# A change to a kernel

A Trainium2 kernel in raw Bass. Each change is traced through the code before it is run; then its result is given, and at the end why.

## The inputs

From the reference program:

~~~python
kernel_name = 'mk_adaln_ffn_d1_seqx_r8_1971d6'
~~~

The reference program's inputs, by name, type and shape:

~~~text
x: float32 [32, 128, 128]
fside_BxS_0: float32 [32, 128]
itok_BxSxS_0_4: int32 [32, 128, 128]
fside_BxSxS_0: float32 [32, 128, 128]
cond_2048: float32 [32, 256]
mask_BxS_ff1: float32 [32, 128]
mask_BxS_ff0: float32 [32, 128]
L0_cond_init_mem: float32 [1, 128]
L0_cond_w_qin: float32 [128, 128]
L0_cond_b_qin: float32 [128]
L0_cond_w_pl: float32 [128, 128]
L0_cond_b_pl: float32 [128]
L0_cond_w_pc: float32 [128, 128]
L0_cond_b_pc: float32 [128]
L0_cond_w_q: float32 [128, 384]
L0_cond_b_q: float32 [128]
L0_cond_w_k: float32 [128, 384]
L0_cond_b_k: float32 [128]
L0_cond_w_v: float32 [128, 384]
L0_cond_b_v: float32 [128]
L0_cond_w_pk: float32 [128, 128]
L0_cond_b_pk: float32 [128]
L0_cond_w_pv: float32 [128, 128]
L0_cond_b_pv: float32 [128]
L0_cond_w_mu: float32 [128, 256]
L0_cond_b_mu: float32 [128]
L0_cond_w_cb: float32 [128, 256]
L0_cond_b_cb: float32 [128]
L0_ffn_in_proj_w: float32 [384, 128]
L0_ffn_in_proj_b: float32 [384]
L0_ffn_out_proj_w: float32 [128, 128]
L0_ffn_out_proj_b: float32 [128]
L0_ffn_ln1_g: float32 [128]
L0_ffn_ln1_b: float32 [128]
L0_ffn_ln2_g: float32 [128]
L0_ffn_ln2_b: float32 [128]
L0_ffn_w_group: float32 [128, 4]
L0_ffn_b_group: float32 [4]
L0_ffn_w_expert: float32 [4, 128, 2]
L0_ffn_b_expert: float32 [4, 2]
L0_ffn_w1: float32 [8, 128, 256]
L0_ffn_b1: float32 [8, 256]
L0_ffn_w2: float32 [8, 256, 128]
L0_ffn_b2: float32 [8, 128]
~~~

## The kernel

This version passes the check below. Parts that the changes do not touch are left out, as marked.

~~~python
from contextlib import ExitStack
import numpy as np
import concourse.bass as bass
from concourse import mybir
F32 = mybir.dt.float32
BF16 = mybir.dt.bfloat16
I32 = mybir.dt.int32
ALU = mybir.AluOpType
ACT = mybir.ActivationFunctionType
AX_X = mybir.AxisListType.X
B, N, D = 32, 128, 128
TOK = B * N
GB = 4
G = B // GB
GT = GB * N
T_ITER = 4
TYPES = 4
ALPHA = 0.2
BIG = float(2.0 ** 53)
NPART = 3
QK = 2 * TYPES
WCOLS = {}
def _columns():
    at = 0
    for name, n in (("bias", 24), ("fside", B), ("qin", D), ("qt", T_ITER * D), ("pk", D), ("pv", D),
                    ("w1t", TYPES), ("w2t", TYPES), ("wk", 3 * D), ("wq", 3 * D), ("v", 3 * D), ("pl", D), ("pc", D),
                    ("mu", 2 * D), ("cb", 2 * D), ("wi", 3 * D), ("wo", D), ("gate", D)):
        WCOLS[name] = (at, at + n)
        at += n
    return at
NW = _columns()
BIAS = {n: i for i, n in enumerate(("qin", "pl", "pc", "q", "k", "mu", "cb", "pk", "pv", "qt0", "qt1", "qt2",
                                    "qt3", "init", "iq", "ik", "ln1g", "ln1b"))}
NW_FIRST = WCOLS["wk"][0]
RCOLS = {"iv": (0, 128), "bo": (128, 256), "ln1g": (256, 384), "ln1b": (384, 512), "ln2g": (512, 640),
         "ln2b": (640, 768), "gate": (768, 780), "bv": (780, 908)}
NR = 908
HEADS = 16
HD = D // HEADS
VW = HD + 1
VWIN = 56
VROW = 192
EXPERTS, FF = 8, 256
GROUPS_E = 4
REGION = TOK + N
ROW = 260
TILES = TOK // N + EXPERTS - 1
SLOTS = TILES + 1
RING = 8
DUMMY = EXPERTS * REGION
W1ROW = FF + FF // 128
FAR = 1 << 20
EPS = 1e-5
CCOLS = {"ident": (0, 128), "ones": (128, 256), "kmask": (256, 260), "qind": (260, 264), "isq": (264, 268),
         "isk": (268, 272), "hmask": (272, 288), "pref": (288, 292), "iota": (292, 300), "base": (300, 308),
         "half": (308, 312), "before": (312, 440), "start": (440, 472), "upto": (472, 536), "tile": (536, 576),
         "regionT": (576, 584)}
NC = 584
WORK = 16000
def shape_constants():
    c = np.zeros((128, NC), np.float32)
    c[:, 0:128] = np.eye(128)
    c[:, 128:256] = 1.0
    for row in range(128):
        b, r = divmod(row, 32)
        part, j = divmod(r, QK)
        if part >= NPART:
            continue
        if j < TYPES:
            c[row, 260 + j] = 1.0
            c[row, 264 + b] = 1.0
        else:
            c[row, 256 + j - TYPES] = 1.0
            c[row, 268 + b] = 1.0
    for p in range(128):
        c[p, 272 + p // HD] = 1.0
    c[:, 288:292] = np.arange(GROUPS_E, 0, -1)
    c[:, 292:300] = np.arange(EXPERTS) - EXPERTS
    c[:, 300:308] = np.arange(EXPERTS) * REGION
    c[:, 308:312] = -0.5
    c[:, 312:440] = np.triu(np.ones((128, 128)), 1)
    c[:, 440:472] = np.arange(32) * N
    c[:, 472:536] = np.tril(np.ones((8, 8))).reshape(-1)
    c[:, 536:576] = np.arange(40)
    c[:, 576:584] = REGION
    return c
def build(nc, x, xT, adj, mask, weights, rowvecs, consts, ids, w1, w2, b2, out):
    sorted_rows = nc.dram_tensor("sorted_rows", (DUMMY + N, ROW), F32, kind="Internal").ap()
    with ExitStack() as ctx:
        def sb(name, shape, dt=F32):
            return ctx.enter_context(nc.sbuf_tensor(name, shape, dt))
        def sem(name):
            return ctx.enter_context(nc.semaphore(name))
# ... lines 94 to 100 left out
        room_v = sb("room_v", [128, 2 * TOK])
        room_w = sb("room_w", [128, WORK])
        penalty = room_p[:, :].bitcast(BF16).rearrange("p (b i m) -> p b i m", b=B, i=TYPES)
        pl_t = room_v[:, 0:TOK]
        adj_s = ctx_t[:, :].bitcast(I32)
        vx = room_v[:, TOK:2 * TOK].rearrange("p (b d) -> p b d", b=B)
        k_m = [room_p[:, :].rearrange("p (h n) -> p h n", h=HEADS),
               room_v[:, :].rearrange("p (h n) -> p h n", h=HEADS)]
        used = {"a": 0, "b": 0, "c": 0}
        rooms = {"a": (room_w, WORK), "b": (room_w, WORK), "c": (room_p, 2 * TOK)}
        def carve(phase, shape, dt=F32):
            n = int(np.prod(shape[1:]))
            words = n if dt != BF16 else n // 2
            room, size = rooms[phase]
            ap = room[:, used[phase]:used[phase] + words]
            used[phase] += words
            assert used[phase] <= size, (phase, used[phase])
            if dt != F32:
                ap = ap.bitcast(dt)
            names = "abcde"[:len(shape) - 1]
            return ap.rearrange(f"p ({' '.join(names)}) -> p {' '.join(names)}", **dict(zip(names, shape[1:])))
        def A(*shape, dt=F32):
            return carve("a", shape, dt)
        def Bf(*shape, dt=F32):
            return carve("b", shape, dt)
        def Cf(*shape, dt=F32):
            return carve("c", shape, dt)
        mask_b = A(128, TOK)
        qkx = A(128, B, T_ITER, QK)
        w_v = A(128, 2, GB, 2, D + QK)
        ck_w2 = A(128, T_ITER * B, TYPES)
        bk_w2 = A(128, T_ITER * B * TYPES)
        key_fold = A(128, 3, T_ITER, B, TYPES)
        kbias = A(128, T_ITER, B, TYPES)
        shared = used["a"]
        w_x = A(128, B, D + TYPES + T_ITER * TYPES)
        used["a"] = shared
        plpc = A(128, 2, GT)
        v_s = A(128, 2, GB, D)
        logit = A(128, GB, N)
        leaky = A(128, GB, N)
        expo = A(128, GB, N)
        prob = A(128, GB, N)
        prob_t = A(128, GB, N)
        msg_s = A(128, GT)
        ctx_raw = A(128, GT)
        t_rhs = sb("t_rhs", [128, TYPES, N], BF16)
        t_lhs = sb("t_lhs", [128, GB, N], BF16)
        q_base = sb("q_base", [128, B])
        elu_z = sb("elu_z", [128, B])
        elu_n = sb("elu_n", [128, B])
        elu_e = sb("elu_e", [128, B])
        elu_s = sb("elu_s", [128, B])
        cmd = sb("cmd", [128, T_ITER, B])
        ck = sb("ck", [128, T_ITER * B])
        cv = sb("cv", [128, T_ITER, B])
        bq_w1 = sb("bq_w1", [128, TYPES])
        query_fold = sb("query_fold", [128, 3, TYPES])
        qbias = sb("qbias", [128, TYPES])
        qk = sb("qk", [128, GB, QK])
        res1 = sb("res1", [128, GB, QK])
        parts = sb("parts", [128, GB, 32], BF16)
        sel_s = sb("sel_s", [128, N], BF16)
        neg_top = sb("neg_top", [128, GB])
        shift = sb("shift", [128, GB])
        total = sb("total", [128, GB])
        inv = sb("inv", [128, GB])
        xc_s = Bf(128, 2, GT)
        q_s = Bf(128, 2, GT)
        k_s = Bf(128, GT)
        v_a = Bf(128, 2, GB, VROW)
        ex = Bf(128, 2, 4, N)
        ex_t = Bf(128, 2, 4, N)
# ... lines 174 to 249 left out
        def W(name, c=0, n=D):
            a = WCOLS[name][0] + c * D
            return w[:, a:a + n]
        def bias(name):
            a = WCOLS["bias"][0] + BIAS[name]
            return w[:, a:a + 1]
        def C(name):
            a, b = CCOLS[name]
            return cst[:, a:b]
        def R(name):
            a, b = RCOLS[name]
            return rowv[:, a:b]
        def bank(name, shape, dt=F32):
            return ctx.enter_context(nc.psum_tensor(name, shape, dt))
        PC = bank("PC", [128, GT])
        V = bank("V", [128, GB, 256])
        T0 = bank("T0", [128, TYPES, N])
        T1 = bank("T1", [128, TYPES, N])
        PT = bank("PT", [128, GB, N])
        M = bank("M", [128, GB, N])
        U = bank("U", [128, GT])
        TB = [T0, T1]
        SEL = PT[:, 0, 0:N // 2].bitcast(BF16)
        SB = [T0, T1]
        PB = [PT, M]
        OB = [PC[:, :].rearrange("p (h d) -> p h d", h=4), U[:, :].rearrange("p (h d) -> p h d", h=4)]
        X0 = V[:, 0:2, :].rearrange("p a c -> p (a c)")
        X1 = V[:, 2:4, :].rearrange("p a c -> p (a c)")
        XT = [T0[:, 0, :], T1[:, 0, :]]
        HT = [PC[:, 0:FF], U[:, 0:FF]]
        YB = [X0[:, 0:D], X1[:, 0:D]]
# ... lines 281 to 299 left out
        def S(name):
            if name not in sems:
                sems[name] = sem(name)
            return sems[name]
        STEPS = T_ITER * G
        UNITS = GB * HEADS // 4
        def groups(eng, body):
            body(0, 0, False, True)
            with eng.Fori(0, (G - 2) // 2) as pair:
                body(2 * pair + 1, 1, True, True)
                body(2 * pair + 2, 0, True, True)
            body(G - 1, 1, True, False)
        def tiles(eng, slot_of):
            for k in range(RING):
                slot_of(k, k)
            with eng.Fori(1, SLOTS // RING) as lap:
                for r in range(RING):
                    slot_of(RING * lap + r, r)
            for k in range(SLOTS, SLOTS + LAST):
                slot_of(k, k % RING)
        def tile_turn(k, r):
            return 2 * (k - r) + 16
        ROUTE = 23
        TOP_LINK, DIFF_LINK, HOT_LINK, SLOT_LINK = 1, 11, 13, 21
        LAST = 6
        def rounds(eng, step):
            with eng.Fori(0, T_ITER - 1) as t:
                for g in range(G):
                    step(t, g, True, True)
            for g in range(G):
                s = (T_ITER - 1) * G + g
                step(T_ITER - 1, g, s + 1 < STEPS, s + 2 < STEPS)
        def after(t, g, k):
            return t + (g + k) // G, (g + k) % G
        def vx_out(copy, eng, read, pair):
            eng.wait_ge(vx_mm, pair + 1)
            bs = slice(2 * pair, 2 * pair + 2)
            vb = V[:, 2 * (pair % 2):2 * (pair % 2) + 2, :]
            copy(vx[:, bs, :], vb[:, :, 0:D])
            copy(qkx[:, bs, :, 0:TYPES], vb[:, :, D:D + TYPES].unsqueeze(2).broadcast_to([128, 2, T_ITER, TYPES]))
            copy(qkx[:, bs, :, TYPES:QK], vb[:, :, D + TYPES:D + TYPES * (1 + T_ITER)]
                 .rearrange("p b (t i) -> p b t i", i=TYPES)).then_inc(read, 1)
        block = ctx.enter_context(nc.Block())
        @block.sync
        def _(sp):
# ... lines 345 to 352 left out
            x_rows = x.rearrange("b n d -> n b d")
            sp.wait_ge(S("u_out"), STEPS + 1)
            sp.dma_start(rows[:, :, D:2 * D], x_rows[:, 0:GB, :]).then_inc(S("in_rows"), 16)
            with sp.Fori(1, G) as g:
# ... lines 357 to 371 left out
            def load_tile(k, r):
                at = sp.value_load(row_i[0:1, bass.ds(k, 1)], min_val=0, max_val=DUMMY)
                sp.dma_start(tile_s[:, r, :], sorted_rows[bass.ds(at, N), :]).then_inc(S(f"in_tile{r}"), 16)
# ... lines 375 to 385 left out
        def _(pool):
# ... lines 387 to 398 left out
            def key_columns(t, g):
                pool.tensor_copy(w_v[:, g % 2, :, :, D + TYPES:D + QK],
                                 key_fold[:, 1:3, bass.ds(t, 1), g * GB:(g + 1) * GB, :]
                                 .rearrange("p c t b i -> p (t b) c i")).then_inc(wv_ready, 1)
# ... lines 403 to 405 left out
            for g in range(G):
                pool.wait_ge(vx_act, g + 1)
                pool.wait_ge(vx_dve, g + 1)
                bs = slice(g * GB, (g + 1) * GB)
                pool.tensor_tensor(vx[:, bs, :], vx[:, bs, :], R("bv").unsqueeze(1).broadcast_to([128, GB, D]), ALU.add)\
                    .then_inc(S("vx_ready"), 1)
            pool.wait_ge(v_done, 1)
            key_columns(0, 2)
            def masked_context(s, t, g):
                pool.wait_ge(S("u_out"), s + 2)
                cols = slice(g * GT, (g + 1) * GT)
                pool.tensor_tensor(ctx_t[:, cols], ctx_raw[:, :], mask_b[:, cols], ALU.mult).then_inc(ctx_done, 1)
            def step(t, g, front, ahead):
                s = t * G + g
                last_round = isinstance(t, int) and t == T_ITER - 1
                if not (last_round and s + 3 >= STEPS):
                    pool.wait_ge(v_done, s + 2)
                    key_columns(*after(t, g, 3))
                if not last_round:
                    masked_context(s, t, g)
            rounds(pool, step)
            pool.wait_ge(ctx_done, STEPS)
            pool.memset(v_a[:, :, :, :], 0.0).then_inc(S("va_zero"), 1)
            pool.wait_ge(S("va_zero"), 1)
# ... lines 430 to 432 left out
            def norm1_power(p):
                pool.wait_ge(S("var_ready"), p + 1)
                pool.tensor_tensor(rstd[:, :], ve[:, :], C("half"), ALU.pow).then_inc(S("rstd_ready"), 1)
            def rows_x1(p):
                pool.wait_ge(S("xn_ready"), p + 1)
                bc = lambda n: R(n).unsqueeze(1).broadcast_to([128, GB, D])
                pool.tensor_tensor(x1_g[:, :, :], xn[:, :, :], bc("ln1g"), ALU.mult).then_inc(S("x1g_ready"), 1)
                pool.wait_ge(S("x1g_ready"), p + 1)
                pool.wait_ge(S("in_rows"), 16 * (p + 1))
                pool.tensor_tensor(rows[:, :, 0:D], x1_g[:, :, :], bc("ln1b"), ALU.add).then_inc(S("row_x1"), 1)
                pool.tensor_copy(rows[:, :, 2 * D + 1:2 * D + 2].bitcast(I32),
                                 id_s[:, bass.ds(p * GB, GB)].unsqueeze(2)).then_inc(S("row_x1"), 1)
            def scatter(p):
                pool.wait_ge(S("route_chain"), p * ROUTE + SLOT_LINK)
                pool.wait_ge(S("row_x1"), 2 * (p + 1)).then_inc(S("passed"), 1)
                for b in range(GB):
                    pool.indirect_dma_start(sorted_rows, bass.IndirectOffsetOnAxis(ap=slot_i[:, b:b + 1], axis=0),
                                            rows[:, b, :], None, bounds_check=DUMMY - 1, oob_is_err=False)\
                        .then_inc(S("scattered"), 16)
            def mask_heads(g, par):
                pool.wait_ge(S("key_ready"), g + 1)
                for h in (4, 5, 6, 7, 12, 13, 14, 15):
                    pool.tensor_tensor(k_m[par][:, h, :], k_s[:, :], C("hmask")[:, h:h + 1].broadcast_to([128, GT]),
                                       ALU.mult).then_inc(S("km_pool"), 1)
            def body(g, par, prev, nxt):
                if prev:
                    norm1_power(g - 1)
                    rows_x1(g - 1)
                if nxt:
                    mask_heads(g + 1, 1 - par)
                if prev:
                    scatter(g - 1)
            mask_heads(0, 0)
            pool.wait_ge(S("u_out"), STEPS + 1)
            pool.memset(pad_row[:, :], 0.0).then_inc(S("pad_ready"), 1)
            pool.wait_ge(S("pad_ready"), 1)
# ... lines 469 to 475 left out
            def slot_of(k, r):
                static = isinstance(k, int)
                if not (static and (k < 3 or k - 3 >= SLOTS)):
                    t, rr = k - 3, (r - 3) % RING
# ... lines 480 to 497 left out
        def _(pe):
# ... lines 499 to 503 left out
            for t in range(T_ITER):
                mm = pe.matmul(M[:, t, 0:B], W("qt", t), q_base[:, :], start=True, stop=True)
            mm.then_inc(cmd_mm, 1)
            pe.wait_ge(cmd_ready, T_ITER)
            cmds = cmd[:, :, :].rearrange("p t b -> p (t b)")
# ... lines 509 to 516 left out
            for c in range(3):
                mm = pe.matmul(U[:, TYPES * c:TYPES * (c + 1)], W("wq", c),
                               w[:, WCOLS["w1t"][0]:WCOLS["w1t"][1]], start=True, stop=True)
            mm.then_inc(qfold_mm, 1)
            pe.wait_ge(in_c, 16)
            pe.wait_ge(ck_ready, 1)
# ... lines 523 to 535 left out
            for b in range(B):
                if b % 2 == 0 and b >= GB:
                    pe.wait_ge(vx_act if b % GB == 0 else vx_dve, b // GB)
                mm = pe.matmul(V[:, b % GB, 0:D + TYPES * (1 + T_ITER)], x_t[:, b * N:(b + 1) * N], w_x[:, b, :],
                               start=True, stop=True)
                if b % 2:
                    mm.then_inc(vx_mm, 1)
            def pc(s, g):
                pe.wait_ge(ctx_done, s + 1)
                pe.wait_ge(plpc_done, s)
                pe.matmul(PC[:, :], W("pc"), ctx_t[:, g * GT:(g + 1) * GT], start=True, stop=True).then_inc(pc_done, 1)
            def v_context(s, g, b):
                pe.wait_ge(wv_ready, s + 1)
                pe.wait_ge(qk_done, s)
                pe.wait_ge(v_evac, s)
                pe.matmul(V[:, b, 0:D + QK], ctx_t[:, g * GT + b * N:g * GT + (b + 1) * N],
                          w_v[:, g % 2, b, 0, :], start=b % 2 == 0, stop=False)
            def v_product(s, g):
                pe.wait_ge(plpc_done, s + 1)
                for b in range(GB):
                    mm = pe.matmul(V[:, b, 0:D + QK], plpc[:, g % 2, b * N:(b + 1) * N],
                                   w_v[:, g % 2, b, 1, :], start=False, stop=b % 2 == 1)
                mm.then_inc(v_done, 1)
            def sel(s):
                pe.wait_ge(parts_done, s + 1)
                if not (isinstance(s, int) and s < 2):
                    pe.wait_ge(pt_evac, s - 1)
                pe.transpose(SEL, parts[:, :, :].rearrange("p b r -> p (b r)"), ident_h[:, :]).then_inc(sel_done, 1)
            def scores(s, g, bs):
                pe.wait_ge(ops_done, s + 1)
                for b in bs:
                    if b == GB // 2:
                        pe.wait_ge(S("lhs_done"), s + 1)
                    pe.wait_ge(red_done, s * GB + max(b - 1, 0))
                    bk = TB[b % 2][:, :, :].rearrange(flat)
                    pe.matmul(bk, ident_h[:, :], penalty[:, g * GB + b, :, :].rearrange("p i m -> p (i m)"),
                              start=True, stop=False)
                    pe.matmul(bk, t_lhs[:, b, :], t_rhs[:, :, :].rearrange("p i m -> p (i m)"),
                              start=False, stop=True).then_inc(t_done, 1)
            def turn(s):
                pe.wait_ge(prob_done, s + 1)
                pe.wait_ge(sel_copied, STEPS if isinstance(s, int) and s + 1 == STEPS else s + 2)
                for b in range(GB):
                    mm = pe.transpose(PT[:, b, :], prob[:, b, :], C("ident"))
                mm.then_inc(pt_done, 1)
            def message(s, g):
                pe.wait_ge(pt_evac, s + 1)
                pe.wait_ge(v_evac, s + 1)
                pe.wait_ge(msg_evac, s + 1)
                for b in range(GB):
                    mm = pe.matmul(M[:, b, :], v_s[:, g % 2, b, :], prob_t[:, b, :], start=True, stop=True)
                mm.then_inc(msg_done, 1)
            def update_context(s, g):
                pe.wait_ge(S("u_out"), s + 1)
                pe.matmul(U[:, :], W("mu", 0), ctx_t[:, g * GT:(g + 1) * GT], start=True, stop=False)
            def update_message(s, g):
                pe.wait_ge(msg_evac, s + 2)
                pe.matmul(U[:, :], W("mu", 1), msg_s[:, :], start=False, stop=True).then_inc(mu_done, 1)
            pe.wait_ge(qbias_ready, 1)
            pe.wait_ge(kbias_ready, 1)
            pc(0, 0)
            pe.wait_ge(S("wv_query"), 2)
            pe.wait_ge(vx_act, B // GB)
            pe.wait_ge(vx_dve, B // GB)
            for b in range(GB):
                v_context(0, 0, b)
            v_product(0, 0)
            pc(1, 1)
            pe.wait_ge(consts_ready, 2)
            sel(0)
            for b in range(GB):
                v_context(1, 1, b)
            v_product(1, 1)
            pe.wait_ge(pl_done, G)
            pe.wait_ge(pen_done, TYPES)
            scores(0, 0, range(GB))
            pe.wait_ge(sel_copied, 1)
            sel(1)
            def step(t, g, front, ahead):
                s, n, m = t * G + g, (g + 1) % G, (g + 2) % G
                if ahead:
                    pc(s + 2, m)
                update_context(s, g)
                if isinstance(t, int) and g == G - 1:
                    query(0, 0)
                    key(0, 0)
                if front:
                    scores(s + 1, n, (0, 1))
                turn(s)
                for h in range(2):
                    if ahead:
                        v_context(s + 2, m, 2 * h)
                        v_context(s + 2, m, 2 * h + 1)
                    if front:
                        scores(s + 1, n, (2 + h,))
                message(s, g)
                if ahead:
                    v_product(s + 2, m)
                if isinstance(t, int) and g == G - 2:
                    pe.wait_ge(qk_done, STEPS)
                    pe.wait_ge(v_evac, STEPS)
                    pe.wait_ge(S("u_out"), STEPS - G + 2)
                    cond(0, 0)
                    cond_rest(0)
                if isinstance(t, int) and g == G - 1:
                    value(0, 0)
                update_message(s, g)
                if ahead:
                    sel(s + 2)
            def cond(g, par):
                pe.matmul(X0, W("cb", 0), x_t[:, bass.ds(g * GT, GT)], start=True, stop=False)
            def cond_rest(g):
                pe.matmul(X0, W("cb", 1), ctx_t[:, bass.ds(g * GT, GT)], start=False, stop=True).then_inc(S("cond_mm"), 1)
            def query(g, par):
                pe.wait_ge(S("cond_ready"), g + 1)
                pe.matmul(X1, W("wi", 0), xc_s[:, par, :], start=True, stop=True).then_inc(S("query_mm"), 1)
            def key(g, par):
                pe.wait_ge(S("cond_ready"), g + 1)
                pe.matmul(X0, W("wi", 1), xc_s[:, par, :], start=True, stop=True).then_inc(S("key_mm"), 1)
            def value(g, par):
                pe.wait_ge(S("key_ready"), g + 1)
                for b in range(GB):
                    mm = pe.matmul(X0[:, b * N:(b + 1) * N], xc_s[:, par, b * N:(b + 1) * N], W("wi", 2),
                                   start=True, stop=True)
                mm.then_inc(S("value_mm"), 1)
            def head_scores(u, g, par, j):
                b, q = divmod(j, 4)
                pe.wait_ge(S("query_ready"), g + 1)
                if b == 0:
                    pe.wait_ge(S("km_dve") if q % 2 == 0 else S("km_pool"), 8 * g + 4 * (q // 2 + 1))
                if not (isinstance(u, int) and u < 2):
                    pe.wait_ge(S("ex_ready"), 4 * (u - 1))
                pe.matmul(SB[j % 2][:, :, :].rearrange(flat), q_s[:, par, b * N:(b + 1) * N],
                          k_m[par][:, 4 * q:4 * q + 4, b * N:(b + 1) * N], start=True, stop=True)\
                    .then_inc(S("scores_mm"), 1)
            def turn_exps(u, j):
                pe.wait_ge(S("ex_ready"), 4 * (u + 1))
                if not (isinstance(u, int) and u < 2):
                    pe.wait_ge(S("ext_ready"), u - 1)
                for h in range(4):
                    mm = pe.transpose(PB[j % 2][:, h, :], ex[:, j % 2, h, :], C("ident"))
                mm.then_inc(S("ext_mm"), 1)
            def weigh(u, g, par, j):
                b, q = divmod(j, 4)
                pe.wait_ge(S("ext_ready"), u + 1)
                pe.wait_ge(S("value_ready"), g + 1)
                if not (isinstance(u, int) and u < 2):
                    pe.wait_ge(S("o_ready"), u - 1)
                for h in range(4):
                    at = VW * (4 * q + h)
                    mm = pe.matmul(OB[j % 2][:, h, 0:VWIN], ex_t[:, j % 2, h, :], v_a[:, par, b, at:at + VWIN],
                                   start=True, stop=True)
                mm.then_inc(S("o_mm"), 1)
            def turn_heads(p):
                pe.wait_ge(S("on_ready"), p + 1)
                for b in range(GB):
                    mm = pe.transpose(X0[:, b * N:(b + 1) * N], o_n[:, b, :], C("ident"))
                mm.then_inc(S("ot_mm"), 1)
            def residual(p, par, b):
                pe.wait_ge(S("ot_ready"), p + 1)
                cols = slice(b * N, (b + 1) * N)
                pe.matmul(X1[:, cols], xc_s[:, par, cols], C("ident"), start=True, stop=False)
                pe.matmul(X1[:, cols], o_t[:, cols], W("wo"), start=False, stop=True).then_inc(S("h_mm"), 1)
            def turn_norm(p):
                pe.wait_ge(S("xn_ready"), p + 1)
                for b in range(GB):
                    mm = pe.transpose(X1[:, b * N:(b + 1) * N], xn[:, b, :], C("ident"))
                mm.then_inc(S("x1t_mm"), 1)
            def gate(p):
                pe.wait_ge(S("x1t_ready"), p + 1)
                for b in range(GB):
                    mm = pe.matmul(X0[:, b * N:b * N + 12], x1_t[:, b * N:(b + 1) * N], W("gate")[:, 0:12],
                                   start=True, stop=True)
                mm.then_inc(S("gate_mm"), 1)
            def rank(p):
                pe.wait_ge(S("route_chain"), p * ROUTE + HOT_LINK)
                pe.matmul(X1[:, 0:GB * EXPERTS], before_h[:, :], oh_h[:, :, :].rearrange("p b e -> p (b e)"),
                          start=True, stop=False)
                for b in range(GB - 1):
                    later = GB - 1 - b
                    pe.matmul(X1[:, (b + 1) * EXPERTS:GB * EXPERTS].rearrange("p (b e) -> p b e", b=later),
                              ones_h[:, :], oh_h[:, b, :].unsqueeze(1).broadcast_to([128, later, EXPERTS]),
                              start=False, stop=False)
                pe.matmul(X1[:, 0:GB * EXPERTS].rearrange("p (b e) -> p b e", b=GB), ones_h[:, :],
                          cs_h[:, :].unsqueeze(1).broadcast_to([128, GB, EXPERTS]), start=False, stop=True)\
                    .then_inc(S("rank_mm"), 1)
            rounds(pe, step)
            pe.wait_ge(S("u_out"), STEPS + 1)
            pe.wait_ge(S("halves_ready"), 2)
            head_scores(0, 0, 0, 0)
# ... lines 726 to 777 left out
            def slot_of(k, r):
                i = r % 2
                static = isinstance(k, int)
                if not (static and k >= SLOTS):
                    pe.wait_ge(S(f"in_tile{r}"), tile_turn(k, r))
# ... lines 783 to 785 left out
                if not (static and (k < 2 or k - 2 >= SLOTS)):
# ... lines 787 to 790 left out
                    for f in range(2):
                        mm = pe.matmul(HT[i][:, f * N:(f + 1) * N], w1_r[:, (r - 2) % 4, f * 128:(f + 1) * 128],
                                       xt_s[:, i, :], start=True, stop=True)
                    mm.then_inc(S("ht_mm"), 1)
                if not (static and (k < 4 or k - 4 >= SLOTS)):
                    e = pe.value_load(exp_i[0:1, bass.ds(k - 4, 1)], min_val=0, max_val=EXPERTS - 1)
# ... lines 797 to 799 left out
                    for f in range(2):
                        mm = pe.matmul(YB[i], ht_s[:, i, f * N:(f + 1) * N], w2_s[:, bass.ds(e * FF + f * D, D)],
                                       start=(f == 0), stop=(f == 1))
                    mm.then_inc(S("y_mm"), 1)
            pe.wait_ge(S("in_experts"), 48)
            pe.wait_ge(S("table_ready"), 2)
            tiles(pe, slot_of)
        @block.vector
        def _(dve):
# ... lines 809 to 820 left out
            def v_columns(batches):
                dve.tensor_copy(w_x[:, batches, 0:D], W("v", 0).unsqueeze(1).broadcast_to([128, B // 2, D]))\
                    .then_inc(wv_const, 1)
# ... lines 824 to 853 left out
            for pair in range(1, B // 2, 2):
                vx_out(dve.tensor_copy, dve, vx_dve, pair)
            dve.wait_ge(vx_act, B // GB)
            dve.wait_ge(vx_dve, B // GB)
            dve.wait_ge(qbias_ready, 1)
            dve.wait_ge(kbias_ready, 1)
            dve.tensor_tensor(qkx[:, :, :, 0:TYPES], qkx[:, :, :, 0:TYPES],
                              qbias[:, :].unsqueeze(1).unsqueeze(1).broadcast_to([128, B, T_ITER, TYPES]), ALU.add)\
                .then_inc(S("qkx_ready"), 1)
            dve.tensor_tensor(qkx[:, :, :, TYPES:QK], qkx[:, :, :, TYPES:QK],
                              kbias[:, :, :, :].rearrange("p t b i -> p b t i"), ALU.add).then_inc(S("qkx_ready"), 1)
            dve.wait_ge(S("qkx_ready"), 2)
            dve.wait_ge(S("vx_ready"), G)
            dve.wait_ge(pl_done, G)
            def pl_times_pc(s, g):
                dve.wait_ge(pc_done, s + 1)
                dve.scalar_tensor_tensor(plpc[:, g % 2, :], PC[:, :], bias("pc"), pl_t[:, g * GT:(g + 1) * GT],
                                         ALU.add, ALU.mult).then_inc(plpc_done, 1)
            def score_columns(s, t, g):
                dve.wait_ge(v_done, s + 1)
                dve.tensor_tensor(qk[:, :, :], V[:, :, D:D + QK],
                                  qkx[:, g * GB:(g + 1) * GB, bass.ds(t, 1), :].rearrange("p b t j -> p (b t) j"),
                                  ALU.add).then_inc(qk_done, 1)
                dve.wait_ge(qk_done, s + 1)
                dve.tensor_copy(parts[:, :, 0:QK], qk[:, :, :]).then_inc(hi_done, 1)
            def score_parts(s):
                dve.wait_ge(hi_done, s + 1)
                dve.tensor_tensor(res1[:, :, :], qk[:, :, :], parts[:, :, 0:QK], ALU.subtract).then_inc(res1_done, 1)
                dve.wait_ge(res1_done, s + 1)
                dve.tensor_copy(parts[:, :, QK:2 * QK], res1[:, :, :]).then_inc(mid_done, 1)
                dve.wait_ge(mid_done, s + 1)
                dve.tensor_tensor(parts[:, :, 2 * QK:3 * QK], res1[:, :, :], parts[:, :, QK:2 * QK], ALU.subtract)\
                    .then_inc(parts_done, 1)
            def v_out(s, g):
                dve.tensor_tensor(v_s[:, g % 2, :, :], V[:, :, 0:D], vx[:, g * GB:(g + 1) * GB, :], ALU.add)\
                    .then_inc(v_evac, 1)
            def score_operands(s):
                dve.wait_ge(sel_done, s + 1)
                if not (isinstance(s, int) and s == 0):
                    dve.wait_ge(S("lhs_done"), s)
                dve.tensor_copy(sel_s[:, :], SEL).then_inc(sel_copied, 1)
                dve.wait_ge(sel_copied, s + 1)
                if not (isinstance(s, int) and s == 0):
                    dve.wait_ge(t_done, s * GB)
                for i in range(TYPES):
                    dve.tensor_scalar(t_rhs[:, i, :], sel_s[:, :], C("kmask")[:, i:i + 1], C("qind")[:, i:i + 1],
                                      ALU.mult, ALU.add)
                for b in range(GB // 2):
                    op = dve.tensor_scalar(t_lhs[:, b, :], sel_s[:, :], C("isq")[:, b:b + 1], C("isk")[:, b:b + 1],
                                           ALU.mult, ALU.add)
                op.then_inc(ops_done, 1)
            def leaky_out(s, h):
                bs = slice(2 * h, 2 * h + 2)
                dve.wait_ge(red_done, s * GB + 2 * h + 2)
                dve.scalar_tensor_tensor(leaky[:, bs, :], logit[:, bs, :], ALPHA, logit[:, bs, :], ALU.mult, ALU.max)\
                    .then_inc(leaky_done, 1)
            def scores_out(s):
                for b in range(GB):
                    dve.wait_ge(t_done, s * GB + b + 1)
                    dve.tensor_reduce(logit[:, b, :], TB[b % 2][:, :, :].rearrange("p i m -> p m i"), AX_X, ALU.max)\
                        .then_inc(red_done, 1)
                leaky_out(s, 0)
                dve.wait_ge(red_done, (s + 1) * GB)
                dve.tensor_reduce(neg_top[:, :], logit[:, :, :], AX_X, ALU.max, negate=True).then_inc(top_done, 1)
                leaky_out(s, 1)
                dve.wait_ge(top_done, s + 1)
                dve.scalar_tensor_tensor(shift[:, :], neg_top[:, :], ALPHA, neg_top[:, :], ALU.mult, ALU.min)\
                    .then_inc(shift_done, 1)
            def inverse(s):
                dve.wait_ge(exp_done, (s + 1) * GB)
                dve.reciprocal(inv[:, :], total[:, :]).then_inc(inv_done, 1)
            pl_times_pc(0, 0)
            score_columns(0, 0, 0)
            v_out(0, 0)
            score_parts(0)
            pl_times_pc(1, 1)
            score_operands(0)
            score_columns(1, 0, 1)
            v_out(1, 1)
            score_parts(1)
            scores_out(0)
            inverse(0)
            score_operands(1)
            def step(t, g, front, ahead):
                s = t * G + g
                tn, n = after(t, g, 2)
                if ahead:
                    pl_times_pc(s + 2, n)
                if front:
                    scores_out(s + 1)
                if ahead:
                    score_columns(s + 2, tn, n)
                    v_out(s + 2, n)
                    score_parts(s + 2)
                if front:
                    inverse(s + 1)
                if ahead:
                    score_operands(s + 2)
            def mask_heads(g, par, heads):
                dve.wait_ge(S("key_ready"), g + 1)
                for h in heads:
                    dve.tensor_scalar(k_m[par][:, h, :], k_s[:, :], C("hmask")[:, h:h + 1], None, ALU.mult)\
                        .then_inc(S("km_dve"), 1)
            def value_out(g, par):
                dve.wait_ge(S("value_mm"), g + 1)
                dve.wait_ge(S("va_ones"), 2)
                dst = v_a[:, par, :, 0:HEADS * VW].rearrange("p b (h c) -> p b h c", c=VW)
                for b in range(GB):
                    op = dve.tensor_tensor(dst[:, b, :, 0:HD],
                                           X0[:, b * N:(b + 1) * N].rearrange("p (h c) -> p h c", c=HD),
                                           R("iv").rearrange("p (h c) -> p h c", c=HD), ALU.add)
                op.then_inc(S("value_ready"), 1)
            def row_tops(u, j):
                i = j % 2
                dve.wait_ge(S("scores_mm"), u + 1)
                if not (isinstance(u, int) and u < 2):
                    dve.wait_ge(S("ex_ready"), 4 * (u - 1))
                dve.tensor_reduce(neg_head[:, i, :], SB[i][:, :, :], AX_X, ALU.max, negate=True)\
                    .then_inc(S("top_ready"), 1)
            def sums_out(u, par, j):
                b, q = divmod(j, 4)
                dve.wait_ge(S("o_mm"), u + 1)
                dve.tensor_copy(o_a[:, par, b * HEADS + 4 * q:b * HEADS + 4 * q + 4, :], OB[j % 2][:, :, 0:VW])\
                    .then_inc(S("o_ready"), 1)
            def heads_out(p, par):
                dve.wait_ge(S("o_ready"), (p + 1) * UNITS)
                dve.reciprocal(rden[:, :], o_a[:, par, :, HD]).then_inc(S("rden_ready"), 1)
                dve.wait_ge(S("rden_ready"), p + 1)
                dve.tensor_tensor(o_n[:, :, :].rearrange("p b (h c) -> p (b h) c", c=HD), o_a[:, par, :, 0:HD],
                                  rden[:, :].unsqueeze(2).broadcast_to([128, GB * HEADS, HD]), ALU.mult)\
                    .then_inc(S("on_ready"), 1)
            def residual_out(p):
                dve.wait_ge(S("h_mm"), (p + 1) * GB)
                dve.tensor_tensor(h_s[:, :, :], X1.rearrange("p (b d) -> p b d", b=GB),
                                  R("bo").unsqueeze(1).broadcast_to([128, GB, D]), ALU.add).then_inc(S("h_ready"), 1)
            def norm1_stats(p):
                dve.wait_ge(S("h_ready"), p + 1)
                for b in range(GB):
                    op = dve.bn_stats(stats[:, b, :], h_s[:, b, :])
                op.then_inc(S("stats_ready"), 1)
            def norm1_variance(p):
                dve.wait_ge(S("stats_ready"), p + 1).then_inc(S("passed"), 1)
                for b in range(GB):
                    op = dve.bn_aggr(mv[:, b, :], stats[:, b, :])
                op.then_inc(S("mv_ready"), 1)
                dve.wait_ge(S("mv_ready"), p + 1)
                dve.tensor_scalar(ve[:, :], mv[:, :, 1], EPS, None, ALU.add).then_inc(S("var_ready"), 1)
            def norm1_out(p):
                dve.wait_ge(S("rstd_ready"), p + 1)
                for b in range(GB):
                    op = dve.tensor_scalar(xn[:, b, :], h_s[:, b, :], mv[:, b, 0:1], rstd[:, b:b + 1],
                                           ALU.subtract, ALU.mult)
                op.then_inc(S("xn_ready"), 1)
# ... lines 1007 to 1070 left out
            dve.tensor_copy(before_h[:, :], C("before")).then_inc(S("halves_ready"), 1)
# ... lines 1072 to 1077 left out
            value_out(0, 0)
            dve.wait_ge(S("u_out"), STEPS + 1)
            row_tops(0, 0)
            row_tops(1, 1)
# ... lines 1082 to 1106 left out
            ROUTE_SLOTS = {10: range(0, 5), 11: range(5, 10), 12: range(10, 13), 13: (), 14: range(13, 19),
# ... lines 1108 to 1118 left out
            def then(ins):
                done[0] += 1
                ins.then_inc(S("table_chain"), 1)
                dve.wait_ge(S("table_chain"), done[0])
# ... lines 1123 to 1145 left out
            def slot_of(k, r):
                static = isinstance(k, int)
                last, i, ri = k - LAST, r % 2, (r - LAST) % 4
                fresh, qi, qq = k - 4, (r - 4) % 4, (r - 4) % RING
# ... lines 1150 to 1183 left out
        def _(act):
# ... lines 1185 to 1209 left out
            def probabilities_out(s):
                act.wait_ge(pt_done, s + 1)
                act.activation(prob_t[:, :, :], PT[:, :, :], ACT.Copy).then_inc(pt_evac, 1)
            def message_out(s, t, g):
                act.wait_ge(msg_done, s + 1)
                for b in range(GB):
                    scale = cv[:, bass.ds(t, 1), g * GB + b:g * GB + b + 1].rearrange("p t b -> p (t b)")
                    op = act.activation(msg_s[:, b * N:(b + 1) * N], M[:, b, :], ACT.Copy, scale=scale)
                op.then_inc(msg_evac, 1)
            def exps(s):
                if not (isinstance(s, int) and s == 0):
                    act.wait_ge(prob_done, s)
                act.wait_ge(shift_done, s + 1)
                for b in range(GB):
                    act.wait_ge(leaky_done, 2 * s + b // 2 + 1)
                    act.activation(expo[:, b, :], leaky[:, b, :], ACT.Exp, bias=shift[:, b:b + 1],
                                   accum_out=total[:, b:b + 1]).then_inc(exp_done, 1)
            def probabilities(s):
                act.wait_ge(inv_done, s + 1)
                if not (isinstance(s, int) and s == 0):
                    act.wait_ge(pt_done, s)
                for b in range(GB):
                    op = act.activation(prob[:, b, :], expo[:, b, :], ACT.Copy, scale=inv[:, b:b + 1])
                op.then_inc(prob_done, 1)
            def left_operands(s):
                act.wait_ge(sel_copied, s + 1)
                if not (isinstance(s, int) and s == 0):
                    act.wait_ge(t_done, s * GB)
                for b in range(GB // 2, GB):
                    op = act.activation(t_lhs[:, b, :], sel_s[:, :], ACT.Identity, scale=C("isq")[:, b:b + 1],
                                        bias=C("isk")[:, b:b + 1])
                op.then_inc(S("lhs_done"), 1)
            def context(s, t, g):
                if isinstance(t, int) and t == T_ITER - 1:
                    act.wait_ge(mu_done, s + 1)
                    act.activation(ctx_t[:, g * GT:(g + 1) * GT], U[:, :], ACT.Identity, bias=bias("mu"))\
                        .then_inc(S("u_out"), 1)
                else:
                    act.wait_ge(ctx_done, G + s)
                    act.wait_ge(mu_done, s + 1)
                    act.activation(ctx_raw[:, :], U[:, :], ACT.Identity, bias=bias("mu")).then_inc(S("u_out"), 1)
            act.wait_ge(cv_ready, 1)
            left_operands(0)
            exps(0)
            left_operands(1)
            probabilities(0)
            def step(t, g, front, ahead):
                s = t * G + g
                probabilities_out(s)
                message_out(s, t, g)
                if isinstance(t, int) and g == G - 2:
                    cond_out(0, 0)
                if front:
                    exps(s + 1)
                context(s, t, g)
                if front:
                    probabilities(s + 1)
                if ahead:
                    left_operands(s + 2)
                if isinstance(t, int) and g == G - 2:
                    query_out(0, 0)
                    key_out(0, 0)
            def cond_out(g, par):
                act.wait_ge(S("cond_mm"), g + 1)
                act.activation(xc_s[:, par, :], X0, ACT.Identity, bias=bias("cb")).then_inc(S("cond_ready"), 1)
            def query_out(g, par):
                act.wait_ge(S("query_mm"), g + 1)
                act.activation(q_s[:, par, :], X1, ACT.Identity, scale=float(HD) ** -0.5, bias=iq_s[:, :]).then_inc(S("query_ready"), 1)
            def key_out(g, par):
                act.wait_ge(S("key_mm"), g + 1)
                act.activation(k_s[:, :], X0, ACT.Identity, bias=bias("ik")).then_inc(S("key_ready"), 1)
            def exponentials(u, j):
                i = j % 2
                act.wait_ge(S("top_ready"), u + 1)
                if not (isinstance(u, int) and u < 2):
                    act.wait_ge(S("ext_mm"), u - 1)
                for h in range(4):
                    act.activation(ex[:, i, h, :], SB[i][:, h, :], ACT.Exp, bias=neg_head[:, i, h:h + 1])\
                        .then_inc(S("ex_ready"), 1)
            def turned_out(u, j):
                i = j % 2
                act.wait_ge(S("ext_mm"), u + 1)
                if not (isinstance(u, int) and u < 2):
                    act.wait_ge(S("o_mm"), u - 1)
                act.activation(ex_t[:, i, :, :], PB[i][:, :, :], ACT.Copy).then_inc(S("ext_ready"), 1)
            def heads_turned(p):
                act.wait_ge(S("ot_mm"), p + 1)
                act.activation(o_t[:, :], X0, ACT.Copy).then_inc(S("ot_ready"), 1)
            def norm1_turned(p):
                act.wait_ge(S("x1t_mm"), p + 1)
                act.activation(x1_t[:, :], X1, ACT.Identity, scale=bias("ln1g"), bias=bias("ln1b"))\
                    .then_inc(S("x1t_ready"), 1)
            def gate_exps(p):
                act.wait_ge(S("route_chain"), p * ROUTE + DIFF_LINK)
                act.activation(eg[:, :, :], dg[:, :, :], ACT.Exp).then_inc(S("gate_exps"), 1)
                act.activation(ee[:, :], nd[:, :], ACT.Exp).then_inc(S("gate_exps"), 1)
            act.activation(iq_s[:, :], bias("iq"), ACT.Copy, scale=float(HD) ** -0.5).then_inc(S("iq_ready"), 1)
            act.wait_ge(S("iq_ready"), 1)
            rounds(act, step)
            act.wait_ge(S("u_out"), STEPS + 1)
            exponentials(0, 0)
            exponentials(1, 1)
# ... lines 1312 to 1341 left out
            def slot_of(k, r):
                static = isinstance(k, int)
                if not (static and k >= SLOTS):
                    e = act.value_load(exp_i[0:1, bass.ds(k, 1)], min_val=0, max_val=EXPERTS - 1)
# ... lines 1346 to 1368 left out
def kernel(**inputs):
    import concourse.bacc as bacc
    from concourse.bass_utils import run_bass_kernel_spmd
    a = {k: np.asarray(v) for k, v in inputs.items()}
    nc = bacc.Bacc("TRN2", target_bir_lowering=False, num_devices=1)
    arrays = layouts(a)
    aps = {n: nc.dram_tensor(n, v.shape, mybir.dt.from_np(v.dtype), kind="ExternalInput").ap()
           for n, v in arrays.items()}
    aps["out"] = nc.dram_tensor("out", (TOK, D), F32, kind="ExternalOutput").ap()
    build(nc, **aps)
    r = run_bass_kernel_spmd(nc, [arrays], core_ids=[0])
    return r.results[0]["out"].reshape(B, N, D)
def layouts(a):
# ... lines 1382 to 1384 left out
    def chunks(m):
        return m.reshape(m.shape[0], -1, 128).transpose(2, 1, 0).reshape(128, -1)
    cols = np.zeros((128, 24), np.float32)
    for n, v in (("qin", c["b_qin"]), ("pl", c["b_pl"]), ("pc", c["b_pc"]), ("q", c["b_q"]), ("k", c["b_k"]),
                 ("mu", c["b_mu"]), ("cb", c["b_cb"]), ("pk", c["b_pk"]), ("pv", c["b_pv"]), ("qt0", bqt[0]),
                 ("qt1", bqt[1]), ("qt2", bqt[2]), ("qt3", bqt[3]), ("init", c["init_mem"][0]),
# ... lines 1391 to 1396 left out
    pieces = {"qin": c["w_qin"].T, "pk": c["w_pk"].T, "pv": c["w_pv"].T,
              "qt": qt[:T_ITER].transpose(2, 0, 1).reshape(128, -1), "wq": c["w_q"], "wk": c["w_k"],
              "fside": a["fside_BxS_0"].T, "w1t": wes[:TYPES, :D].T, "w2t": wes[:TYPES, D:].T,
              "pl": c["w_pl"].T, "pc": c["w_pc"].T, "v": chunks(c["w_v"]), "mu": chunks(c["w_mu"]),
              "cb": chunks(c["w_cb"]), "wi": f["in_proj_w"].T, "wo": f["out_proj_w"].T, "gate": gates, "bias": cols}
    rowvecs = np.concatenate([f["in_proj_b"][2 * D:], f["out_proj_b"], f["ln1_g"], f["ln1_b"], f["ln2_g"],
# ... lines 1403 to 1416 left out
~~~

## The check

Each version is built for the chip and then run in the instruction-level simulator with its race detector on. The run must end, and the outputs must be finite and agree with the reference within bounds. A version can fail by a data race, a semaphore race, a deadlock, NaN or inf, wrong values, a read of memory that it has not written, or a refusal by the build. The simulator fills memory that was never written with NaN and refuses most reads of bytes that still belong to an earlier tile.

## Change 1, to the kernel above

~~~diff
--- before.py
+++ after.py
@@ -611,37 +611,37 @@
             scores(0, 0, range(GB))
             pe.wait_ge(sel_copied, 1)
             sel(1)
+            pc(2, 2)
             def step(t, g, front, ahead):
                 s, n, m = t * G + g, (g + 1) % G, (g + 2) % G
-                if ahead:
-                    pc(s + 2, m)
-                update_context(s, g)
-                if isinstance(t, int) and g == G - 1:
+                last_round = isinstance(t, int)
+                if last_round and g == G - 1:
                     query(0, 0)
                     key(0, 0)
                 if front:
                     scores(s + 1, n, (0, 1))
                 turn(s)
-                for h in range(2):
-                    if ahead:
-                        v_context(s + 2, m, 2 * h)
-                        v_context(s + 2, m, 2 * h + 1)
-                    if front:
-                        scores(s + 1, n, (2 + h,))
+                if front:
+                    scores(s + 1, n, (2, 3))
+                if ahead:
+                    for b in range(GB):
+                        v_context(s + 2, m, b)
+                    v_product(s + 2, m)
                 message(s, g)
+                if not (last_round and s + 3 >= STEPS):
+                    pc(s + 3, (g + 3) % G)
                 if ahead:
-                    v_product(s + 2, m)
-                if isinstance(t, int) and g == G - 2:
+                    sel(s + 2)
+                update_context(s, g)
+                if last_round and g == G - 2:
                     pe.wait_ge(qk_done, STEPS)
                     pe.wait_ge(v_evac, STEPS)
                     pe.wait_ge(S("u_out"), STEPS - G + 2)
                     cond(0, 0)
                     cond_rest(0)
-                if isinstance(t, int) and g == G - 1:
+                if last_round and g == G - 1:
                     value(0, 0)
                 update_message(s, g)
-                if ahead:
-                    sel(s + 2)
             def cond(g, par):
                 pe.matmul(X0, W("cb", 0), x_t[:, bass.ds(g * GT, GT)], start=True, stop=False)
             def cond_rest(g):
@@ -934,21 +934,22 @@
             scores_out(0)
             inverse(0)
             score_operands(1)
+            pl_times_pc(2, 2)
             def step(t, g, front, ahead):
                 s = t * G + g
                 tn, n = after(t, g, 2)
-                if ahead:
-                    pl_times_pc(s + 2, n)
                 if front:
                     scores_out(s + 1)
                 if ahead:
                     score_columns(s + 2, tn, n)
+                    score_parts(s + 2)
                     v_out(s + 2, n)
-                    score_parts(s + 2)
                 if front:
                     inverse(s + 1)
                 if ahead:
                     score_operands(s + 2)
+                if not (isinstance(t, int) and s + 3 >= STEPS):
+                    pl_times_pc(s + 3, (g + 3) % G)
             def mask_heads(g, par, heads):
                 dve.wait_ge(S("key_ready"), g + 1)
                 for h in heads:
@@ -1256,16 +1257,16 @@
             def step(t, g, front, ahead):
                 s = t * G + g
                 probabilities_out(s)
+                if front:
+                    exps(s + 1)
                 message_out(s, t, g)
                 if isinstance(t, int) and g == G - 2:
                     cond_out(0, 0)
                 if front:
-                    exps(s + 1)
-                context(s, t, g)
-                if front:
                     probabilities(s + 1)
                 if ahead:
                     left_operands(s + 2)
+                context(s, t, g)
                 if isinstance(t, int) and g == G - 2:
                     query_out(0, 0)
                     key_out(0, 0)
~~~

### Trace

**Step 1. The diff in order.**
- PE prologue: `pc(2, 2)` is added after `sel(1)` (bank PC, `pc_done`).
- PE step: `pc` moves from s+2 at the head to s+3 after `message(s)`. `update_context` moves behind `sel(s + 2)`. Scores for b=2,3 go before all `v_context` calls. `v_product(s + 2)` moves ahead of `message(s)`. `sel(s + 2)` moves ahead of the update. Touched, among others: PC, V, T0, T1, M, PT, U, `w_v`, `plpc`, `v_s`.
- DVE prologue: `pl_times_pc(2, 2)` is added.
- DVE step: `pl_times_pc(s + 3)` moves to the end, and `score_parts` goes before `v_out`.
- ACT step: `exps(s + 1)` goes before `message_out`, and `context(s)` goes after `left_operands(s + 2)`.

**Step 2. Do the counts of pc still fit?** G=8 and STEPS=32. The PE issues pc 0, 1, 2, then s+3 for s=0..28, which gives 32. The DVE guard `s + 3 >= STEPS` gives the same 32. At s=0, `pc(3, 3)` waits `ctx_done` >= 4 and `plpc_done` >= 3; the latter is met by the DVE prologue. At s=12 it is `pc(15, 7)`, with `ctx_done` >= 16. Since `masked_context(k)` brings the count to G+k+1, that wait covers k=7, the writer of group 7. At s=28, `pc(31, 7)` waits `ctx_done` >= 32, which covers k=23. The counts close.

**Step 3. Can pl_times_pc(s+3) overwrite plpc under a reader?** It writes slot (s+3)%2, last read by `v_product(s + 1)`. It waits `pc_done` >= s+4, and `pc(s+3)` stands behind that product on the PE. The Trainium skill (TensorE page) states that MATMULs start and complete in program order, so the read is over. For the prologue, `pl_times_pc(2, 2)` writes slot 0, and `pc(2, 2)` stands behind `v_product(0, 0)`. Bank PC is released by `plpc_done` >= s+3. Closed.

**Step 4. Bank V and its start flags.** `V` has 256 fp32 columns per b, so b=0,1 share one bank and b=2,3 the other. `start=b % 2 == 0` opens each bank on its first context matmul, and b=1 and 3 overwrite on cleared bits. The products then accumulate over all four. The order 0,1,2,3 is kept. The release is `qk_done` >= s+2 and `v_evac` >= s+2, so both DVE readers of the previous contents are finished. `v_out` going later only delays `v_evac`. Closed.

**Step 5. Does v_s survive until message reads it?** The reader is `pe.matmul(M[:, b, :], v_s[:, g % 2, b, :], prob_t[:, b, :], ...)`. The writer is `dve.tensor_tensor(v_s[:, g % 2, :, :], V[:, :, 0:D], ...)`. The buffer `v_s = A(128, 2, GB, D)` has two slots, and G is even, so steps s and s+2 share one.

At s=0, `message(0, 0)` reads slot 0 and `v_out(2, 2)` writes slot 0. In the old order the PE issued `message(0)` and then `v_product(2)`. The DVE reached `v_out(2)` only after `v_done` >= 3, and that increment implied `message(0)` was complete. In the new order `v_product(2)` is issued first, so `v_done` reaches 3 with `message(0)` still to come.

**Step 6. Does any other wait order v_out(2) behind message(0)?** DVE step 0 is now:
- `scores_out(1)`: waits `t_done` up to 8, then `red_done` and `top_done`. The scores(1) matmuls precede `message(0)`.
- `score_columns(2)`: waits `v_done` >= 3 and `qk_done` >= 3.
- `score_parts(2)`: waits `hi_done`, `res1_done` and `mid_done`, all from the DVE itself.
- `v_out(2, 2)`: has no wait of its own.

None of these derives from `msg_done` or from anything after `message(0)`. The new `pc_done` >= 4 wait, which does stand behind `message(0)`, is in `pl_times_pc(3)`, after `v_out(2)`.

On the other side, `message(0)` waits `pt_evac` >= 1, `v_evac` >= 1 and `msg_evac` >= 1. The `v_evac` wait is a lower bound for step 0's data and does not hold back the write that makes it 3. Going through V does not help either: bank V is finished by `v_product(2)`, ahead of the message.

So the PE read and the DVE write of `v_s[:, 0]` are unordered. The middle trip s=12 has the same pair, `message(12)` against `v_out(14)`, both in slot 0. The last trip with `ahead` is s=29, where `message(29)` meets `v_out(31)` in slot 1. This is a write-after-read race on every trip with `ahead`.

**Step 7. Is w_v exposed as well?** `key_columns(*after(t, g, 3))` waits `v_done` >= s+2 and writes slot (s+3)%2, last read by `v_product(s + 1)`, whose increment makes that count. Closed.

**Step 8. PT, parts and sel_s.** `sel(s + 2)` waits `pt_evac` >= s+1, so ACT has emptied PT. `turn(s + 1)` waits `sel_copied` >= s+3. `parts` is rewritten after `score_operands(s + 1)` has waited `sel_done` >= s+2. `sel_s` is held by `lhs_done` >= s+2. Closed.

**Step 9. ACT order.** `exps(s + 1)` waits `prob_done` >= s+1 before it overwrites `expo`. `total` was read by `inverse(s)`, whose `inv_done` preceded those probabilities. `msg_s` is rewritten by `message_out(s + 1)` only after `context(s)` has waited `mu_done` >= s+1. `prob_t` is rewritten after `message_out` waited for the previous message. Closed.

**Step 10. Is there a cycle of waits?** In step 0, scores(1) feed `scores_out(1)` and then `exps(1)`. `v_product(2)` needs `plpc_done` >= 3, made in the prologue. `message(0)` needs only `probabilities_out(0)` and earlier counts. `sel(2)` needs `parts_done` >= 3, which the DVE makes before it blocks on `sel_done`. `left_operands(2)` needs `sel_copied` >= 3, which follows `sel(2)`. `context(0)` then needs `mu_done` >= 1, and `update_message(0)` has its `msg_evac` from `message_out(0)`. No cycle appears.

**Step 11. Last-round transition.** At s=30 the PE waits `qk_done` and `v_evac` of 32 and `u_out` >= 26 before `cond` writes X0. `cond_out` precedes `context(30)` on ACT, while `update_message(30)` needs only `message_out(30)`, which is earlier. `query(0, 0)` and `key(0, 0)` wait `cond_ready`. `xc_s` overlays `mask_b`, whose last Pool read is covered by `ctx_done` >= 32 in `pc(31)`. Closed.

**Step 12. Forecast.** The one fault found is that `v_product(s + 2)` now releases `v_out(s + 2)` before `message(s)` has read the same half of `v_s`. The missing order exists on any schedule and appears first in step 0. A race detector should report it ahead of any comparison of values, which could also go wrong if the write lands early. No lines left out sit inside the bodies concerned. The expected failure is a data race on `v_s` between DVE and PE.

Verdict before the run: it fails with a data race (chance of passing: 3 in 100).

### Result

The version failed with a data race.

~~~text
RaceCondition: Single-core race (core 0)
WRITE(room_w) without proper synchronization with prior op READ(room_w) which is PE instruction #105, but this WRITE is only synchronized with PE instructions through #104.
Prior Instruction I-1267 :  PE Matmult wait:S[msg_evac]>=R[PE_tmp_1213] out=[dt.float32@M_set:[[512, 128], [1, 128]]] in=[dt.float32@room_w_set+14464:[[16000, 128], [1, 128]], dt.float32@room_w_set+11392:[[16000, 128], [1, 128]]] start_tensor_calc=True stop_tensor_calc=True tile_size=(128, 128) tile_position=(0, 0) 
Current Instruction I-4387 : DVE TensorTensor out=[dt.float32@room_w_set+11392:[[16000, 128], [1, 512]]] in=[dt.float32@V_set:[[1024, 128], [256, 4], [1, 128]], dt.float32@room_v_set+5120:[[8192, 128], [1, 512]]] op=AluOpType.add  update:S[v_evac]++1
~~~

## Trying a fix

Step 5 found this fault. PE instruction #105, I-1267, is the `message` read of `v_s` at room_w+11392; DVE I-4387 is `v_out` writing from that address, ordered only through #104. A repair must put a `msg_done` wait before that write, which keeps the early `v_product`.

~~~diff
--- before.py
+++ after.py
@@ -886,4 +886,6 @@
                     .then_inc(parts_done, 1)
             def v_out(s, g):
+                if not (isinstance(s, int) and s < 2):
+                    dve.wait_ge(msg_done, s - 1)
                 dve.tensor_tensor(v_s[:, g % 2, :, :], V[:, :, 0:D], vx[:, g * GB:(g + 1) * GB, :], ALU.add)\
                     .then_inc(v_evac, 1)
~~~

`v_out(s + 2)` now waits `msg_done` >= s+1, the completion of `message(s)`, the last reader of its half. The prologue's first writes need no wait. A cycle is the new risk, but `message(s)` needs `pt_evac` >= s+1, `v_evac` >= s+1 and `msg_evac` >= s+1, all reached without `v_out(s + 2)`, and the PE work ahead of it needs only earlier DVE work. A hidden second race remains possible but none is visible. Chance of passing: 90 in 100.

The patched version passed the check.

The run confirms that the wait for `message(s)` orders the write, and that no other fault shows in the simulator; the patched version was not run on a chip. It cures the fault and keeps the early `v_product`. It gives up the overlap of `v_out(s + 2)` with `message(s)`, and DVE work behind that write waits too. Putting `v_product` back behind `message` would also order the pair, but undoes that reordering. Nor must the wait be on `msg_done`, as the try put it: the count of `msg_evac` that `update_message(s)` waits for follows the completion of `message(s)` and would order the write too.

## Why change 1 failed

A semaphore orders a write only behind work whose completion its counted increment implies. Before the change `message(s)` was issued ahead of `v_product(s + 2)`. PE matmuls complete in program order (Trainium skill, TensorE page), so the wait on `v_done` in `score_columns` also protected the later `v_out`.

A chip could be harmed too: the Trainium skill's overview calls unsynchronised access to the same memory a real hazard, and an early write hands `message(s)` the values of step s+2.

The trace in hindsight. Forecast and cause were right; steps 5 and 6 decided it, and both hold. Recounted: 3 + 29 = 32 `pc` calls; `t_done` 8 for `scores_out(1)`; `pc_done` >= 4 only after `v_out(2, 2)`; last pair `message(29)` and `v_out(31)`, slot 1. The pass of the patched version, which keeps the new order, supports steps 2 to 4 and 7 to 11 in the simulator. No deciding step rested on left-out lines.

To carry over. When a matmul whose semaphore releases a later writer is moved ahead of another PE reader, list every buffer whose reuse that semaphore guarded, and check that for each either some wait of the writer still implies that reader's completion, directly or through other semaphores, or there are enough slots for the new distance between reader and next writer. The same holds for any instruction whose completion semaphore stood for earlier work of its engine.
